# A change to a kernel

A Trainium2 kernel in Tile for eight cores. Each change is traced through the code before it is run; then its result is given, and at the end why.

## The inputs

From the reference program:

~~~python
kernel_name = 'mk_seq_postln_d1_jaxref_r8_fe4c9a'
~~~

The reference program's inputs, by name, type and shape, before any split over the cores:

~~~text
L0_attn_X: bfloat16 [32, 256, 128]
L0_attn_Wq: bfloat16 [2, 8, 128, 16]
L0_attn_Wk: bfloat16 [2, 8, 128, 16]
L0_attn_Wv: bfloat16 [2, 8, 128, 16]
L0_attn_W_G: bfloat16 [2, 128, 128]
L0_attn_W_O: bfloat16 [2, 128, 128]
L0_attn_gn_w: bfloat16 [2, 128]
L0_attn_gn_b: bfloat16 [2, 128]
L0_attn_ln1_w: bfloat16 [2, 128]
L0_attn_ln1_b: bfloat16 [2, 128]
L0_attn_ln2_w: bfloat16 [2, 128]
L0_attn_ln2_b: bfloat16 [2, 128]
L0_attn_ffn_w1: bfloat16 [2, 128, 512]
L0_attn_ffn_b1: bfloat16 [2, 512]
L0_attn_ffn_w2: bfloat16 [2, 512, 128]
L0_attn_ffn_b2: bfloat16 [2, 128]
L0_ffn_ln_g: bfloat16 [128]
L0_ffn_ln_b: bfloat16 [128]
L0_ffn_wq: bfloat16 [128, 128]
L0_ffn_wk: bfloat16 [128, 128]
L0_ffn_wv: bfloat16 [128, 128]
L0_ffn_wo: bfloat16 [128, 128]
L0_ffn_gate_w: bfloat16 [8, 128]
L0_ffn_w1: bfloat16 [8, 128, 512]
L0_ffn_b1: bfloat16 [8, 512]
L0_ffn_w2: bfloat16 [8, 512, 128]
L0_ffn_b2: bfloat16 [8, 128]
~~~

## The kernel

This version passes the check below.

~~~python
import numpy as np
import ml_dtypes
import concourse.bass as bass
from concourse import mybir
F32 = mybir.dt.float32
BF16 = mybir.dt.bfloat16
I32 = mybir.dt.int32
OP = mybir.AluOpType
AF = mybir.ActivationFunctionType
X = mybir.AxisListType.X
EPS = 1e-5
RET_BIAS = 15.0
MOE_BIAS = 0.0
RET_STEP = 0.0
DVE_NEWTON = (0, 2)
D = 128
L = 256
HEADS = 8
HD = 16
def input_shard_spec():
    c8 = ("core_a", "core_b", "hbm")
    c4 = ("core_b", "hbm")
    return {
        "L0_attn_X": (c8, None, None),
        "L0_ffn_w1": (c4, None, None),
        "L0_ffn_b1": (c4, None),
        "L0_ffn_w2": (c4, None, None),
        "L0_ffn_b2": (c4, None),
    }
def _tables():
    half = HD // 2
    pos = np.arange(L, dtype=np.float64)
    base = (np.arange(0, HD, 2, dtype=np.float64) + 0.4 * HD) / (1.4 * HD)
    sc = base[None, :] ** (pos / 512.0)[:, None]
    inv = 1.0 / 10000.0 ** (np.arange(half, dtype=np.float64) / half)
    ang = pos[:, None] * inv[None, :]
    gam = (1.0 - np.exp(np.linspace(np.log(1 / 32), np.log(1 / 64), HEADS))).astype(np.float32)
    lg = np.log(gam.astype(np.float64))
    sgn = np.tile(np.array([-1.0, 1.0]), half)
    dup = lambda t: np.repeat(t, 2, axis=-1)
    out = []
    for s, g in ((sc, 1.0), (1.0 / sc, -1.0)):
        c = dup(np.cos(ang) * s)
        n = dup(np.sin(ang) * s) * sgn[None, :]
        dec = np.exp(g * lg[:, None] * (pos - 128.0)[None, :])
        for t in (c, n):
            full = dec[:, :, None] * t[None, :, :]
            out.append(full.transpose(0, 2, 1).reshape(D, L))
    return np.stack(out, axis=1)
def _constants():
    tab = _tables()
    p = np.arange(128)
    ident = np.eye(128)
    caus = (np.arange(64)[None, :] >= (p % 64)[:, None]).astype(np.float64)
    blk = (p[None, :] // HD == p[:, None] // HD).astype(np.float64)
    perm = np.zeros((128, 2, 2, 128))
    for c in range(2):
        for q in range(128):
            perm[q, c, q % 2, 64 * c + q // 2] = 1.0
    bf = np.concatenate(
        [ident, tab.reshape(128, -1), caus, blk, perm.reshape(128, -1)], axis=1
    ).astype(ml_dtypes.bfloat16)
    m2 = np.stack([(p // HD) % 2 == 0, (p // HD) % 2 == 1], axis=1)
    m8 = np.stack([(p // 4) % 8 == j for j in range(8)], axis=1)
    f = np.concatenate([m2, m8], axis=1).astype(np.float32)
    return bf, f
PE, ACT, DVE, POOL = "pe", "act", "dve", "pool"
class Buf:
    def __init__(self, tag=None):
        self.tag, self.tile, self.first, self.last = tag, None, None, None
        self.writers, self.readers = [], []
class Op:
    def __init__(self, alts, prio, table, avail, name):
        self.alts, self.bias, self.table, self.avail, self.name = alts, prio, table, avail, name
        self.deps, self.succ, self.alloc, self.free = set(), [], [], []
        self.start = self.end = self.eng = self.skip = None
        self.cp = None
class Plan:
    SLOTS = {"A": 2, "B": 4, "pt": 6}
    SWITCH = 1.283
    EPS = 0.02
    MODE = 0.13
    PHASE = 70.0
    PEN1 = {DVE: 0.3}
    PEN2 = {ACT: 0.4}
    def __init__(self):
        self.ops = []
    def op(self, eng, dur, fn, r=(), w=(), prio=0.0, table=None, avail=0.0, after=(), name=""):
        dur = dur * (1 if eng == PE else 1)
        alts = [(eng, dur, fn)] if isinstance(eng, str) else [(e, d, fn) for e, d in eng]
        o = Op(alts, prio, table, avail, name)
        for b in r:
            o.deps.update(b.writers)
        for b in w:
            o.deps.update(b.writers)
            o.deps.update(b.readers)
        o.deps.update(after)
        o.deps.discard(None)
        for b in list(r) + list(w):
            if b.tag:
                if b.first is None:
                    b.first = o
                b.last = o
        for b in r:
            b.readers.append(o)
        for b in w:
            b.writers.append(o)
        for b in set(list(r) + list(w)):
            if b.tag:
                self.bufs = getattr(self, "bufs", [])
                if b not in self.bufs:
                    self.bufs.append(b)
        self.ops.append(o)
        return o
    @staticmethod
    def lat(a, b):
        if a == PE:
            return 0.03 if b == PE else 0.25
        if b == PE:
            return 0.2
        if a == b:
            return 0.03 if a == ACT else 0.125
        return 0.15
    def schedule(self):
        for b in self.bufs:
            b.first.alloc.append(b)
            b.last.free.append(b)
        for o in self.ops:
            for d in o.deps:
                d.succ.append(o)
        for o in reversed(self.ops):
            d = min(x[1] for x in o.alts)
            o.cp = d + max((x.cp + self.lat(o.alts[0][0], x.alts[0][0]) for x in o.succ), default=0.0)
        free = {k: [0.0] * n for k, n in self.SLOTS.items()}
        mode = [("full",)]
        clock = {PE: 0.0, ACT: 0.0, DVE: 0.0, POOL: 0.0}
        table = None
        need = {o: len(o.deps) for o in self.ops}
        ready = [o for o in self.ops if not o.deps]
        order = []
        while ready:
            cands = []
            for o in ready:
                t = o.avail
                ok = True
                cnt = {}
                for b in o.alloc:
                    cnt[b.tag] = cnt.get(b.tag, 0) + 1
                for k, n in cnt.items():
                    if len(free[k]) < n:
                        ok = False
                    else:
                        t = max(t, sorted(free[k])[n - 1])
                if not ok:
                    continue
                if o.skip is not None and o.skip.eng == DVE:
                    cands.append(((o.skip.end, None, 0.0, None, False), o))
                    continue
                best = None
                for e, d, fn in o.alts:
                    r = t
                    for p in o.deps:
                        r = max(r, p.end + self.lat(p.eng, e))
                    st = max(r, clock[e])
                    sw = e == ACT and o.table is not None and table is not None and table not in o.table
                    pen = (self.PEN1 if st < self.PHASE else self.PEN2).get(e, 0.0) if len(o.alts) > 1 else 0.0
                    if best is None or st + d + pen < key - 1e-9:
                        best, key = (st, e, d, fn, sw), st + d + pen
                    if e == PE:
                        cost = self.MODE if (o.table or ("full",)) != mode[0] else 0.0
                        best = (st + cost, e, d, fn, False)
                cands.append((best, o))
            if not cands:
                raise RuntimeError("plan deadlock")
            eff = lambda c: c[0][0] + (self.SWITCH if c[0][4] else 0.0)
            lo = min(cands, key=lambda c: eff(c))
            e = lo[0][1]
            lim = eff(lo) + self.EPS
            pool = [c for c in cands if c[0][1] == e and (eff(c) <= lim or (c[0][4] and c[0][0] <= lim and c[1].cp + c[1].bias > lo[1].cp + lo[1].bias))]
            (st, e, d, fn, sw), o = max(pool, key=lambda c: c[1].cp + c[1].bias)
            if e is None:
                e, fn = DVE, (lambda _: None)
                clock[DVE] -= 0.0
                skipped = True
            else:
                skipped = False
            if sw:
                st += self.SWITCH
            if e == ACT and o.table is not None and (table is None or table not in o.table):
                table = o.table[0]
            if e == PE:
                mode[0] = o.table or ("full",)
            o.start, o.end, o.eng, o.fn = st, st + d, e, fn
            if not skipped:
                clock[e] = o.end
            for b in o.alloc:
                free[b.tag].sort()
                free[b.tag].pop(0)
            for b in o.free:
                free[b.tag].append(o.end + 0.25)
            ready.remove(o)
            order.append(o)
            for x in o.succ:
                need[x] -= 1
                if need[x] == 0:
                    ready.append(x)
        assert len(order) == len(self.ops)
        order.sort(key=lambda o: o.start)
        return order
def kernel(tc, ins, outs):
    nc = tc.nc
    V, S, P, T = nc.vector, nc.scalar, nc.gpsimd, nc.tensor
    cb_np, cf_np = _constants()
    cb_d = nc.inline_tensor(cb_np, name="kconst_bf")
    cf_d = nc.inline_tensor(cf_np, name="kconst_f32")
    groups = [[0], [1], [2], [3]]
    with (
        tc.sbuf_pool(name="const", bufs=1) as cp,
        tc.sbuf_pool(name="work", bufs=1) as wp,
        tc.sbuf_pool(name="keep", bufs=1) as kp,
        tc.sbuf_pool(name="expp", bufs=6) as ep,
        tc.psum_pool(name="psA", bufs=2) as pa,
        tc.psum_pool(name="psB", bufs=4) as pb,
    ):
        x0 = cp.tile([128, 8, 128], BF16, name="x0")
        xd = ins["L0_attn_X"][:, :, :].rearrange("b (t p) d -> p (b t) d", p=128)
        cb = cp.tile([128, cb_np.shape[1]], BF16, name="cb")
        cf = cp.tile([128, cf_np.shape[1]], F32, name="cf")
        ident = cb[:, 0:128]
        tabs = [cb[:, 128 + 256 * i : 384 + 256 * i] for i in range(4)]
        caus = cb[:, 1152:1216]
        blk = cb[:, 1216:1344]
        perm = cb[:, 1344:1856].rearrange("p (c t q) -> p c t q", c=2, t=2)
        m2 = cf[:, 0:2]
        m8 = cf[:, 2:10]
        def load(name, src, shape, dt=BF16, eng=None):
            t = cp.tile(shape, dt, name=name)
            (eng or nc.sync).dma_start(out=t[:], in_=src)
            return t
        def loadx(g, eng):
            a, b = g[0] * 2, g[-1] * 2 + 2
            eng.dma_start(out=x0[:, a:b, :], in_=xd[:, a:b, :])
        hw = {n: cp.tile([128, 2, 128], BF16, name=n) for n in ("Wq", "Wk", "Wv")}
        def loadw(n, l, eng):
            eng.dma_start(
                out=hw[n][:, l, :].rearrange("d (h e) -> d h e", h=HEADS),
                in_=ins["L0_attn_" + n][l, :, :, :].rearrange("h d e -> d h e"),
            )
        vs = cp.tile([30, 128], BF16, name="vs")
        loadx(groups[0], nc.sync)
        nc.scalar.dma_start(out=cb[:, 0:128], in_=cb_d[:, 0:128])
        nc.scalar.dma_start(out=vs[0:2, :], in_=ins["L0_attn_ln1_w"][:, :])
        nc.scalar.dma_start(out=vs[2:4, :], in_=ins["L0_attn_ln1_b"][:, :])
        loadw("Wq", 0, nc.sync)
        loadw("Wk", 0, nc.sync)
        nc.scalar.dma_start(out=vs[4:6, :], in_=ins["L0_attn_gn_w"][:, :])
        nc.scalar.dma_start(out=vs[6:8, :], in_=ins["L0_attn_gn_b"][:, :])
        nc.sync.dma_start(out=vs[8:10, :], in_=ins["L0_attn_ln2_w"][:, :])
        nc.sync.dma_start(out=vs[10:12, :], in_=ins["L0_attn_ln2_b"][:, :])
        nc.scalar.dma_start(out=vs[12:20, :], in_=ins["L0_attn_ffn_b1"][:, :].rearrange("l (k p) -> (l k) p", p=128))
        nc.sync.dma_start(out=vs[20:28, :], in_=ins["L0_ffn_b1"][:, :].rearrange("l (k p) -> (l k) p", p=128))
        nc.sync.dma_start(out=vs[28:29, :], in_=ins["L0_ffn_ln_g"][:].unsqueeze(0))
        nc.sync.dma_start(out=vs[29:30, :], in_=ins["L0_ffn_ln_b"][:].unsqueeze(0))
        nc.scalar.dma_start(out=cb[:, 128:1856], in_=cb_d[:, 128:1856])
        loadw("Wv", 0, nc.sync)
        WG = load("WG", ins["L0_attn_W_G"][:, :, :].rearrange("l d e -> d l e"), [128, 2, 128], eng=nc.scalar)
        nc.sync.dma_start(out=cf[:], in_=cf_d[:, :])
        WO = load("WO", ins["L0_attn_W_O"][:, :, :].rearrange("l d e -> d l e"), [128, 2, 128])
        for g in groups[1:]:
            loadx(g, nc.sync)
        W1 = load("W1", ins["L0_attn_ffn_w1"][:, :, :].rearrange("l d f -> d l f"), [128, 2, 512])
        W2 = load("W2", ins["L0_attn_ffn_w2"][:, :, :].rearrange("l (k p) d -> p l k d", p=128), [128, 2, 4, 128])
        b2 = load("b2", ins["L0_attn_ffn_b2"][:, :].partition_broadcast(128), [128, 2, 128])
        for n in ("Wq", "Wk", "Wv"):
            loadw(n, 1, nc.sync)
        fw = {n: load(n, ins["L0_ffn_" + n][:, :], [128, 128]) for n in ("wq", "wk", "wv", "wo")}
        E1 = load("E1", ins["L0_ffn_w1"][:, :, :].rearrange("l d f -> d l f"), [128, 2, 512])
        E2 = load("E2", ins["L0_ffn_w2"][:, :, :].rearrange("l (k p) d -> p l k d", p=128), [128, 2, 4, 128])
        e2 = load("e2", ins["L0_ffn_b2"][:, :].partition_broadcast(128), [128, 2, 128])
        vf = cp.tile([128, 30], F32, name="vf")
        l1w, l1b, gnw, gnb, l2w, l2b = ([vf[:, 2 * i + l : 2 * i + l + 1] for l in range(2)] for i in range(6))
        b1 = vf[:, 12:20].rearrange("p (l k) -> p l k", l=2)
        e1 = vf[:, 20:28].rearrange("p (l k) -> p l k", l=2)
        lg = vf[:, 28:30]
        plan = Plan()
        OPA = plan.op
        E = {ACT: S, DVE: V, POOL: P}
        hs = {n: cp.tile([128, 2, 128], BF16, name=n + "s") for n in ("Wq", "Wk")}
        WvC = cp.tile([128, 2, 128], BF16, name="WvC")
        vm = cp.tile([128, 16], F32, name="vm")
        WOh = cp.tile([128, 2, 128], BF16, name="WOh")
        WOb = cp.tile([128, 2, 128], BF16, name="WOb")
        zero = cp.tile([128, 128], BF16, name="zero")
        W = {(n, l): Buf() for n in ("q", "k", "v", "o") for l in range(2)}
        def prep(l):
            pr = 0.0 if l == 0 else -12.0
            av = 6.0 if l == 0 else 14.0
            for n, key in (("Wq", "q"), ("Wk", "k")):
                src = hw[n][:, l, :].rearrange("d (a two) -> d a two", two=2)
                dst = hs[n][:, l, :].rearrange("d (a two) -> d a two", two=2)
                for i in range(2):
                    OPA([(DVE, 0.13), (POOL, 0.18)] if l == 0 else POOL, 0.18,
                        lambda e, dst=dst, src=src, i=i: E[e].tensor_copy(out=dst[:, :, i], in_=src[:, :, 1 - i]),
                        w=[W[key, l]], prio=pr, avail=av)
            w3 = hw["Wv"][:, l, :].rearrange("d (h e) -> d h e", h=8)
            OPA(DVE, 0.2, lambda e: V.tensor_reduce(out=vm[:, 8 * l : 8 * l + 8], in_=w3, axis=X, op=OP.add),
                w=[W["v", l]], prio=pr, avail=av + 1)
            OPA(DVE, 0.2, lambda e: V.scalar_tensor_tensor(
                out=WvC[:, l, :].rearrange("d (h e) -> d h e", h=8),
                in0=vm[:, 8 * l : 8 * l + 8].unsqueeze(2).to_broadcast([128, 8, 16]),
                scalar=-1.0 / HD, in1=w3, op0=OP.mult, op1=OP.add,
            ), w=[W["v", l]], prio=pr, avail=av + 1)
            OPA(POOL, 0.26, lambda e: P.tensor_scalar(out=WOh[:, l, :], in0=WO[:, l, :], scalar1=0.5, scalar2=1.0, op0=OP.mult, op1=OP.mult), w=[W["o", l]], prio=pr, avail=10.0)
            OPA(POOL, 0.34, lambda e: P.tensor_scalar(out=WOb[:, l, :], in0=WO[:, l, :], scalar1=gnb[l], scalar2=0.5, op0=OP.mult, op1=OP.mult), w=[W["o", l]], prio=pr, avail=10.0)
        wqh = cp.tile([128, 128], BF16, name="wqh")
        vaug = [kp.tile([128, 2 * len(g), 32, 5], BF16, name=f"vaug{gi}") for gi, g in enumerate(groups)]
        B2, ZB, VA = Buf(), Buf(), Buf()
        OPA(POOL, 0.2, lambda e: P.memset(zero[:], 0.0), w=[ZB])
        def prep2():
            OPA(POOL, 0.26, lambda e: P.tensor_scalar(out=wqh[:], in0=fw["wq"][:], scalar1=0.5, scalar2=1.0, op0=OP.mult, op1=OP.mult), w=[B2], prio=-15.0, avail=14.0)
            for gi in range(len(groups)):
                OPA(POOL, 0.25, lambda e, gi=gi: P.memset(vaug[gi][:, :, :, 4], 1.0), w=[VA], prio=-15.0)
        class Ctx:
            def __init__(self, bt):
                self.gi = bt
                self.a = 2 * bt
                self.ne = DVE if bt in DVE_NEWTON else POOL
            def t(self, tag, shape, dt=BF16, bufs=None):
                kw = {} if bufs is None else {"bufs": bufs}
                return wp.tile(shape, dt, tag=f"{tag}{self.gi}", name=f"{tag}{self.gi}", **kw)
        N, NT = 256, 2
        EXPT = ("exp",)
        GELT = ("gelu",)
        TANT = ("gelu", "exp")
        PS = {
            "A": lambda: pa.tile([128, 2, 512], F32, tag="A", name="psA"),
            "B": lambda: pb.tile([128, 512], F32, tag="B", name="psB"),
            "pt": lambda: ep.tile([128, 2, 512], BF16, tag="pt", name="pt"),
        }
        def tl(b):
            if b.tile is None:
                b.tile = PS[b.tag]()
            return b.tile
        class SB(Buf):
            def __init__(self, c, tag, shape, dt=BF16, bufs=None):
                super().__init__()
                self.mk = lambda: c.t(tag, shape, dt, bufs)
        def sb(b):
            if b.tile is None:
                b.tile = b.mk()
            return b.tile
        VF = Buf()
        pvs = Buf("B")
        OPA(PE, 0.1, lambda e: T.transpose(tl(pvs)[:].bitcast(BF16)[:, 0:30], vs[:, :], ident[0:30, 0:30]), w=[pvs], avail=5.0, prio=50)
        OPA(DVE, 0.1, lambda e: V.tensor_copy(out=vf[:], in_=tl(pvs)[:].bitcast(BF16)[:, 0:30]), r=[pvs], w=[VF], prio=50)
        def newton(c, y, ve, h, n, e, pr):
            G = V if e == DVE else P
            tiny = 0.075 if e == DVE else 0.155
            ptr = 0.085 if e == DVE else 0.24
            y0 = SB(c, "rs_y0", [128, 64], F32)
            f = lambda b: sb(b)[:].rearrange("p a b -> p (a b)")[:, 0:n] if len(sb(b).shape) == 3 else sb(b)[:, 0:n]
            OPA(e, tiny, lambda _: G.tensor_scalar(
                out=f(y0).bitcast(I32), in0=f(ve).bitcast(I32), scalar1=-0.5, scalar2=float(0x5F3759DF),
                op0=OP.mult, op1=OP.add), r=[ve], w=[y0], prio=pr)
            cur = y0
            for it in range(2):
                a = SB(c, "rs_a", [128, 64], F32)
                yo = y if it == 1 else SB(c, "rs_y1", [128, 64], F32)
                if n <= 4:
                    def st1(_, a=a, cur=cur):
                        for k in range(n):
                            yk = f(cur)[:, k : k + 1]
                            G.tensor_scalar(out=f(a)[:, k : k + 1], in0=yk, scalar1=f(h)[:, k : k + 1], scalar2=yk, op0=OP.mult, op1=OP.mult)
                    OPA(e, ptr * n, st1, r=[cur, h], w=[a], prio=pr)
                else:
                    OPA(e, tiny, lambda _, a=a, cur=cur: G.tensor_tensor(out=f(a), in0=f(cur), in1=f(cur), op=OP.mult), r=[cur], w=[a], prio=pr)
                    OPA(e, tiny, lambda _, a=a: G.tensor_tensor(out=f(a), in0=f(a), in1=f(h), op=OP.mult), r=[h], w=[a], prio=pr)
                if e == DVE:
                    OPA(e, tiny, lambda _, a=a, cur=cur, yo=yo: V.scalar_tensor_tensor(out=f(yo), in0=f(a), scalar=1.5, in1=f(cur), op0=OP.add, op1=OP.mult), r=[a, cur], w=[yo], prio=pr)
                else:
                    OPA(e, tiny, lambda _, a=a: P.tensor_scalar(out=f(a), in0=f(a), scalar1=1.5, scalar2=1.0, op0=OP.add, op1=OP.mult), w=[a], prio=pr)
                    OPA(e, tiny, lambda _, a=a, cur=cur, yo=yo: P.tensor_tensor(out=f(yo), in0=f(a), in1=f(cur), op=OP.mult), r=[a, cur], w=[yo], prio=pr)
                cur = yo
        def rsqrt(c, v, vap, n, tag, pr, eps=EPS, scale=1.0, e=None):
            e = e or c.ne
            G = V if e == DVE else P
            tiny = 0.075 if e == DVE else 0.155
            ve, h, y = SB(c, "rs_ve", [128, 64], F32), SB(c, "rs_h", [128, 64], F32), SB(c, tag, [128, 64], F32)
            OPA(e, tiny, lambda _: G.tensor_scalar(out=sb(ve)[:, 0:n], in0=vap(), scalar1=scale, scalar2=eps, op0=OP.mult, op1=OP.add), r=[v], w=[ve], prio=pr)
            OPA(e, tiny, lambda _: G.tensor_scalar(out=sb(h)[:, 0:n], in0=vap(), scalar1=-0.5 * scale, scalar2=-0.5 * eps, op0=OP.mult, op1=OP.add), r=[v], w=[h], prio=pr)
            newton(c, y, ve, h, n, e, pr)
            return y
        def ln_stats(c, src, sap, pr):
            st, mv = SB(c, "bst", [128, NT, 6], F32), SB(c, "bmv", [128, NT, 2], F32)
            for t in range(NT):
                OPA(DVE, 0.2, lambda _, t=t: V.bn_stats(out=sb(st)[:, t, :], in_=sap()[:, t, :]), r=[src], w=[st] if t == 0 else [st], prio=pr)
            def agg(_):
                for t in range(NT):
                    V.bn_aggr(out=sb(mv)[:, t, :], in_=sb(st)[:, t, :])
            OPA(DVE, 0.15, agg, r=[st], w=[mv], prio=pr)
            return mv
        def ln_norm(c, src, sap, mv, r, rap, tag, pr, d):
            dst = SB(c, tag, [128, NT, 128])
            def go(_):
                for t in range(NT):
                    V.tensor_scalar(
                        out=sb(dst)[:, t, :], in0=sap()[:, t, :], scalar1=sb(mv)[:, t, 0:1], scalar2=rap(t),
                        op0=OP.subtract, op1=OP.mult,
                    )
            OPA(DVE, d * NT, go, r=[src, mv, r], w=[dst], prio=pr)
            return dst
        def transp(src, pr, tag="B"):
            ps = Buf("B")
            def go(_):
                v = tl(ps)[:].bitcast(BF16)
                for t in range(NT):
                    T.transpose(v[:, t * 128 : t * 128 + 128], sb(src)[:, t, :], ident)
            OPA(PE, 0.22, go, r=[src], w=[ps], prio=pr)
            return ps, lambda: tl(ps)[:].bitcast(BF16)[:, 0:N]
        def affine_T(c, xn, w, b, tag, pr):
            ps, ap = transp(xn, pr)
            hT = SB(c, tag, [128, N])
            def go(e):
                if e == DVE:
                    V.tensor_scalar(out=sb(hT)[:], in0=ap(), scalar1=w, scalar2=b, op0=OP.mult, op1=OP.add)
                else:
                    S.activation(sb(hT)[:], ap(), AF.Identity, bias=b, scale=w)
            OPA([(DVE, 0.32), (ACT, 0.45)], 0, go, r=[ps, VF], w=[hT], prio=pr)
            return hT
        def layernorm_T(c, src, sap, w, b, tag, pr, stat=None, stat_ap=None):
            mv = ln_stats(c, stat or src, stat_ap or sap, pr)
            r = rsqrt(c, mv, lambda: sb(mv)[:, :, 1], NT, "lnr", pr)
            xn = ln_norm(c, src, sap, mv, r, lambda t: sb(r)[:, t : t + 1], "xn", pr, 0.223)
            return affine_T(c, xn, w, b, tag, pr)
        def evac(dst, dap, src, sap, pr, n=N):
            def go(e):
                if e == ACT:
                    S.activation(dap(), sap(), AF.Copy)
                else:
                    V.tensor_copy(out=dap(), in_=sap())
            OPA([(ACT, 0.05 + n * 0.000833), (DVE, 0.068 + n / 960.0)], 0, go, r=[src], w=[dst], prio=pr)
        def ffn(c, hT, w1, bias, w2, b2t, resid, pr, permute=False):
            gts, hs_ = [], []
            for k0 in (0, 2):
                ps = Buf("B")
                def mm(_, ps=ps, k0=k0):
                    for k in range(2):
                        T.matmul(tl(ps)[:, k * N : k * N + N], lhsT=w1[:, (k0 + k) * 128 : (k0 + k) * 128 + 128], rhs=sb(hT)[:], start=True, stop=True, skip_group_check=True)
                hs_.append(OPA(PE, 0.44, mm, r=[hT], w=[ps], prio=pr))
                gt = SB(c, f"gelu{k0}", [128, 2, N])
                for k in range(2):
                    OPA(ACT, 0.36, lambda _, ps=ps, k=k, k0=k0, gt=gt: S.activation(
                        sb(gt)[:, k, :], tl(ps)[:, k * N : k * N + N], AF.Gelu, bias=bias[:, k0 + k : k0 + k + 1], scale=1.0),
                        r=[ps, VF], w=[gt], prio=pr, table=GELT)
                gts.append(gt)
            o = Buf("B")
            o3 = lambda: tl(o)[:, 0:N].rearrange("p (t d) -> p t d", d=128)
            def second(half):
                for t in range(NT):
                    for k in range(2):
                        g = sb(gts[half])[:, k, :]
                        w = g.rearrange("p (q two) -> p two q", two=2)[:, t, :] if permute else g[:, t * 128 : t * 128 + 128]
                        T.matmul(o3()[:, t, :], lhsT=w, rhs=w2[:, 2 * half + k, :], start=False, stop=(half == 1 and k == 1), skip_group_check=True)
            def go0(_):
                T.matmul(o3(), lhsT=ident, rhs=b2t.unsqueeze(1).to_broadcast([128, NT, 128]), start=True, stop=False, skip_group_check=True)
                for _b, rap in resid:
                    rr = rap()
                    if permute:
                        for t in range(NT):
                            for ch in range(2):
                                T.matmul(o3()[:, t, :], lhsT=perm[:, ch, t, :], rhs=rr[:, ch, :], start=False, stop=False, skip_group_check=True)
                    else:
                        T.matmul(o3(), lhsT=ident, rhs=rr, start=False, stop=False, skip_group_check=True)
                second(0)
            OPA(PE, 0.22 + len(resid) * (0.44 if permute else 0.22) + 0.44, go0, r=[gts[0]] + [b for b, _ in resid], w=[o], prio=pr, after=[hs_[1]])
            OPA(PE, 0.44, lambda _: second(1), r=[gts[1]], w=[o], prio=pr)
            return o, o3
        def retention(c, l, xin, xap, pr, stat=None, stat_ap=None):
            hT = layernorm_T(c, xin, xap, l1w[l], l1b[l], "hT", pr, stat, stat_ap)
            qk = []
            for i, (n, key) in enumerate((("Wk", "k"), ("Wq", "q"))):
                q = SB(c, "rot" + n, [128, N])
                tb = cb[:, 640 - 512 * i : 1152 - 512 * i]
                ps = Buf("B")
                def mm(_, ps=ps, n=n):
                    T.matmul(tl(ps)[:, 0:N], lhsT=hw[n][:, l, :], rhs=sb(hT)[:], start=True, stop=True, skip_group_check=True)
                    T.matmul(tl(ps)[:, N : 2 * N], lhsT=hs[n][:, l, :], rhs=sb(hT)[:], start=True, stop=True, skip_group_check=True)
                OPA(PE, 0.44, mm, r=[hT, W[key, l]], w=[ps], prio=pr)
                ab = SB(c, "rotAB", [128, 512], bufs=2)
                OPA(DVE, 0.6, lambda _, ps=ps, ab=ab, tb=tb: V.tensor_tensor(out=sb(ab)[:], in0=tl(ps)[:], in1=tb, op=OP.mult), r=[ps], w=[ab], prio=pr, avail=7.0)
                OPA([(DVE, 0.2), (POOL, 0.6)], 0, lambda e, ab=ab, q=q: E[e].tensor_tensor(out=sb(q)[:], in0=sb(ab)[:, 0:N], in1=sb(ab)[:, N : 2 * N], op=OP.add), r=[ab], w=[q], prio=pr)
                qk.append(q)
            k, q = qk
            kE = SB(c, "kE", [128, 2, N])
            kEs = [Buf(), Buf()]
            for i in range(2):
                OPA([(DVE, 0.2), (POOL, 0.45)], 0, lambda e, i=i: E[e].tensor_scalar(
                    out=sb(kE)[:, i, :], in0=sb(k)[:], scalar1=m2[:, i : i + 1], scalar2=1.0, op0=OP.mult, op1=OP.mult),
                    r=[k], w=[kEs[i]], prio=pr)
            pv = Buf("B")
            def mmv(_):
                for t in range(NT):
                    T.matmul(tl(pv)[:, t * 128 : t * 128 + 128], lhsT=sb(hT)[:, t * 128 : t * 128 + 128], rhs=WvC[:, l, :], start=True, stop=True, skip_group_check=True)
            OPA(PE, 0.22, mmv, r=[hT, W["v", l]], w=[pv], prio=pr)
            v = SB(c, "v", [128, NT, 128])
            evac(v, lambda: sb(v)[:], pv, lambda: tl(pv)[:, 0:N].rearrange("p (t d) -> p t d", d=128), pr)
            pk = Buf("B")
            def trk(_):
                for t in range(NT):
                    T.transpose(tl(pk)[:].bitcast(BF16)[:, t * 128 : t * 128 + 128], sb(k)[:, t * 128 : t * 128 + 128], ident)
            OPA(PE, 0.22, trk, r=[k], w=[pk], prio=pr)
            kt = SB(c, "kt", [128, NT, 128])
            evac(kt, lambda: sb(kt)[:], pk, lambda: tl(pk)[:].bitcast(BF16)[:, 0:N].rearrange("p (t d) -> p t d", d=128), pr)
            pst = Buf("B")
            def stm(_):
                for i, (t, n) in enumerate(((0, 64), (0, 128), (1, 64))):
                    T.matmul(tl(pst)[:, i * 128 : i * 128 + 128], lhsT=sb(kt)[0:n, t, :], rhs=sb(v)[0:n, t, :], start=True, stop=True, skip_group_check=True)
            OPA(PE, 0.4, stm, r=[kt, v], w=[pst], prio=pr)
            st = SB(c, "st", [128, 3, 128])
            OPA(DVE, 0.47, lambda _: V.tensor_tensor(
                out=sb(st)[:], in0=tl(pst)[:, 0:384].rearrange("p (s d) -> p s d", s=3),
                in1=blk.unsqueeze(1).to_broadcast([128, 3, 128]), op=OP.mult), r=[pst], w=[st], prio=pr)
            pms, scs = [], []
            for gp in range(2):
                ps = Buf("A")
                def sc(_, ps=ps, gp=gp):
                    for va in range(2):
                        for t in range(NT):
                            for gg in range(2):
                                for hf in range(2):
                                    r0 = 32 * (2 * gp + gg)
                                    tok = t * 128 + hf * 64
                                    col = (va * 2 + t) * 64
                                    T.matmul(
                                        tl(ps)[64 * hf : 64 * hf + 64, gg, col : col + 64],
                                        lhsT=sb(kE)[r0 : r0 + 32, va, tok : tok + 64], rhs=sb(q)[r0 : r0 + 32, tok : tok + 64],
                                        start=True, stop=True, skip_group_check=True, tile_position=(r0, 64 * hf),
                                    )
                scs.append(OPA(PE, 0.3, sc, r=[kEs[0], kEs[1], q], w=[ps], prio=pr, table=("r32",)))
                pm = SB(c, f"pm{gp}", [128, 2, 4, 64])
                def mask(e, ps=ps, pm=pm):
                    src = tl(ps)[:, :, 0:256].rearrange("p a (c n) -> p a c n", n=64)
                    if e == DVE:
                        V.tensor_tensor(out=sb(pm)[:], in0=src, in1=caus.unsqueeze(1).unsqueeze(1).to_broadcast([128, 2, 4, 64]), op=OP.mult)
                    else:
                        S.activation(sb(pm)[:], src, AF.Copy)
                o1 = OPA([(DVE, 0.6), (ACT, 0.478)], 0, mask, r=[ps], w=[pm], prio=pr)
                def sel(_, pm=pm):
                    P.tensor_tensor(out=sb(pm)[:], in0=sb(pm)[:], in1=caus.unsqueeze(1).unsqueeze(1).to_broadcast([128, 2, 4, 64]), op=OP.mult)
                o2 = OPA(POOL, 1.1, sel, w=[pm], prio=pr)
                o2.skip = o1
                pms.append(pm)
            pg = Buf("B")
            OPA(PE, 0.22, lambda _: T.matmul(tl(pg)[:, 0:N], lhsT=WG[:, l, :], rhs=sb(hT)[:], start=True, stop=True, skip_group_check=True), r=[hT], w=[pg], prio=pr)
            th, g2 = SB(c, "th", [128, N]), SB(c, "g2", [128, N])
            OPA(ACT, 0.27, lambda _: S.activation(sb(th)[:], tl(pg)[:, 0:N], AF.Tanh, scale=0.5), r=[pg], w=[th], prio=pr, table=TANT)
            OPA(DVE, 0.335, lambda _: V.scalar_tensor_tensor(out=sb(g2)[:], in0=sb(th)[:], scalar=1.0, in1=tl(pg)[:, 0:N], op0=OP.add, op1=OP.mult), r=[th, pg], w=[g2], prio=pr)
            py = Buf("B")
            def state(_):
                y4 = tl(py)[:, 0:N]
                T.matmul(y4, lhsT=zero[:], rhs=cb[:, 0:N], start=True, stop=False, skip_group_check=True)
                T.matmul(y4[:, 128:256], lhsT=sb(q)[:, 128:256], rhs=sb(st)[:, 1, :], start=False, stop=False, skip_group_check=True)
                for t in range(NT):
                    T.matmul(
                        y4[64:128, t * 128 : t * 128 + 128], lhsT=sb(q)[:, t * 128 + 64 : t * 128 + 128], rhs=sb(st)[:, 2 * t, :],
                        start=False, stop=False, skip_group_check=True, tile_position=(0, 64),
                    )
            OPA(PE, 0.6, state, r=[st, q, ZB], w=[py], prio=pr, after=scs)
            def diag(_):
                y4 = tl(py)[:, 0:N]
                for t in range(NT):
                    for h in range(8):
                        gg, gp, va = (h // 2) % 2, h // 4, h % 2
                        for hf in range(2):
                            r0 = 64 * hf
                            T.matmul(
                                y4[r0 : r0 + 64, t * 128 + 16 * h : t * 128 + 16 * h + 16],
                                lhsT=sb(pms[gp])[r0 : r0 + 64, gg, va * 2 + t, :], rhs=sb(v)[r0 : r0 + 64, t, 16 * h : 16 * h + 16],
                                start=False, stop=True, skip_group_check=True, tile_position=(r0, r0),
                            )
            OPA(PE, 0.6, diag, r=pms + [v], w=[py], prio=pr, table=("r64",))
            sq = SB(c, "sq", [128, N], F32)
            OPA(ACT, 0.264, lambda _: S.activation(sb(sq)[:], tl(py)[:, 0:N], AF.Square), r=[py], w=[sq], prio=pr)
            ss = SB(c, "ss", [128, NT * 8], F32)
            OPA(DVE, 0.335, lambda _: V.tensor_reduce(out=sb(ss)[:], in_=sb(sq)[:].rearrange("p (a e) -> p a e", e=16), axis=X, op=OP.add), r=[sq], w=[ss], prio=pr)
            rg = rsqrt(c, ss, lambda: sb(ss)[:], NT * 8, "rg", pr, scale=1.0 / HD)
            z = SB(c, "z", [128, NT, 128])
            OPA(DVE, 0.335, lambda _: V.tensor_tensor(
                out=sb(z)[:].rearrange("p t (h e) -> p (t h) e", e=16),
                in0=tl(py)[:, 0:N].rearrange("p (a e) -> p a e", e=16), in1=sb(rg)[:, 0 : NT * 8].unsqueeze(2).to_broadcast([128, NT * 8, 16]), op=OP.mult,
            ), r=[py, rg], w=[z], prio=pr)
            pz, pzap = transp(z, pr)
            u = SB(c, "u", [128, N])
            OPA(DVE, 0.4, lambda _: V.scalar_tensor_tensor(out=sb(u)[:], in0=pzap(), scalar=gnw[l], in1=sb(g2)[:], op0=OP.mult, op1=OP.mult), r=[pz, g2, VF], w=[u], prio=pr)
            po = Buf("B")
            o3 = lambda: tl(po)[:, 0:N].rearrange("p (t d) -> p t d", d=128)
            def out(_):
                T.matmul(o3(), lhsT=ident, rhs=xap(), start=True, stop=False, skip_group_check=True)
                for t in range(NT):
                    s = slice(t * 128, t * 128 + 128)
                    T.matmul(tl(po)[:, s], lhsT=sb(g2)[:, s], rhs=WOb[:, l, :], start=False, stop=False, skip_group_check=True)
                for t in range(NT):
                    s = slice(t * 128, t * 128 + 128)
                    T.matmul(tl(po)[:, s], lhsT=sb(u)[:, s], rhs=WOh[:, l, :], start=False, stop=True, skip_group_check=True)
            OPA(PE, 0.66, out, r=[u, g2, W["o", l], xin], w=[po], prio=pr)
            x1 = SB(c, "x1", [128, NT, 128])
            evac(x1, lambda: sb(x1)[:], po, o3, pr)
            h2 = layernorm_T(c, x1, lambda: sb(x1)[:], l2w[l], l2b[l], "hT2", pr, po, o3)
            resid = [(x1, lambda: sb(x1)[:])]
            if l == 1:
                resid.append((X0, lambda: x0[:, c.a : c.a + NT, :]))
            return ffn(c, h2, W1[:, l, :], b1[:, l, :], W2[:, l, :, :], b2[:, l, :], resid, pr, l == 1)
        def softmax_pre(c, z, zap, pr):
            mv = ln_stats(c, z, zap, pr)
            e = c.ne
            G = V if e == DVE else P
            tiny = 0.075 if e == DVE else 0.155
            ve, h, rr = (SB(c, n, [128, 2, NT], F32) for n in ("ve2", "h2", "rr2"))
            for i, (m, a) in enumerate(((1.0 + EPS, EPS * EPS), (1.0, EPS))):
                OPA(e, tiny, lambda _, i=i, m=m, a=a: G.tensor_scalar(out=sb(ve)[:, i, :], in0=sb(mv)[:, :, 1], scalar1=m, scalar2=a, op0=OP.mult, op1=OP.add), r=[mv], w=[ve], prio=pr)
                OPA(e, tiny, lambda _, i=i, m=m, a=a: G.tensor_scalar(out=sb(h)[:, i, :], in0=sb(mv)[:, :, 1], scalar1=-0.5 * m, scalar2=-0.5 * a, op0=OP.mult, op1=OP.add), r=[mv], w=[h], prio=pr)
            newton(c, rr, ve, h, 2 * NT, e, pr)
            xn = ln_norm(c, z, zap, mv, rr, lambda t: sb(rr)[:, 0, t : t + 1], "xn", pr, 0.32)
            xT = affine_T(c, xn, lg[:, 0:1], lg[:, 1:2], "hT", pr)
            c.xm = ln_norm(c, z, zap, mv, rr, lambda t: sb(rr)[:, 1, t : t + 1], "xm", pr, 0.32)
            c.q, k = SB(c, "sq_q", [128, N]), SB(c, "sk", [128, N])
            for wt, d in ((fw["wk"], k), (wqh, c.q)):
                ps = Buf("B")
                OPA(PE, 0.22, lambda _, ps=ps, wt=wt: T.matmul(tl(ps)[:, 0:N], lhsT=wt[:], rhs=sb(xT)[:], start=True, stop=True, skip_group_check=True), r=[xT, B2], w=[ps], prio=pr)
                evac(d, lambda d=d: sb(d)[:], ps, lambda ps=ps: tl(ps)[:, 0:N], pr)
            kx = SB(c, "kx", [128, 8, N])
            c.kx, c.kxs = kx, [Buf() for _ in range(8)]
            for j in range(8):
                OPA([(DVE, 0.2), (POOL, 0.45)], 0, lambda e, j=j: E[e].tensor_scalar(
                    out=sb(kx)[:, j, :], in0=sb(k)[:], scalar1=m8[:, j : j + 1], scalar2=1.0, op0=OP.mult, op1=OP.mult), r=[k], w=[c.kxs[j]], prio=pr)
            pv = Buf("B")
            def mmv(_):
                for t in range(NT):
                    T.matmul(tl(pv)[:, t * 128 : t * 128 + 128], lhsT=sb(xT)[:, t * 128 : t * 128 + 128], rhs=fw["wv"][:], start=True, stop=True, skip_group_check=True)
            OPA(PE, 0.22, mmv, r=[xT], w=[pv], prio=pr)
            c.va = Buf()
            evac(c.va, lambda: vaug[c.gi][:, :, :, 0:4], pv, lambda: tl(pv)[:, 0:N].rearrange("p (t h d) -> p t h d", t=NT, d=4), pr)
        last_exp = [None]
        def attention(c, pr):
            acc = Buf("B")
            zop = OPA(PE, 0.27, lambda _: T.matmul(tl(acc)[:, 0:320], lhsT=zero[:], rhs=cb[:, 0:320], start=True, stop=False, skip_group_check=True), r=[ZB, c.kxs[0]], w=[acc], prio=pr)
            for j in range(8):
                for rp in range(2):
                    ps, pt = Buf("A"), Buf("pt")
                    def sc(_, j=j, rp=rp, ps=ps):
                        for kb in range(2):
                            for rr in range(2):
                                r0 = 32 * (2 * rp + rr)
                                T.matmul(
                                    tl(ps)[:, rr, kb * L : kb * L + L],
                                    lhsT=sb(c.kx)[r0 : r0 + 32, j, kb * 128 : kb * 128 + 128],
                                    rhs=sb(c.q)[r0 : r0 + 32, :], start=True, stop=True,
                                )
                    OPA(PE, 0.45, sc, r=[c.kxs[j], c.q], w=[ps], prio=pr, table=("r32",))
                    last_exp[0] = OPA(ACT, 0.904, lambda _, ps=ps, pt=pt: S.activation(tl(pt)[:], tl(ps)[:], AF.Exp), r=[ps], w=[pt], prio=pr, table=EXPT, after=[last_exp[0]])
                    def pvm(_, j=j, rp=rp, pt=pt):
                        for rr in range(2):
                            h = 8 * (2 * rp + rr) + j
                            for qb in range(2):
                                for kb in range(2):
                                    T.matmul(
                                        tl(acc)[:, qb * 160 + 5 * h : qb * 160 + 5 * h + 5],
                                        lhsT=tl(pt)[:, rr, kb * L + qb * 128 : kb * L + qb * 128 + 128],
                                        rhs=vaug[c.gi][:, kb, h, :], start=False, stop=(kb == 1), skip_group_check=True,
                                    )
                    OPA(PE, 0.2, pvm, r=[pt, c.va, VA], w=[acc], prio=pr)
            a4 = lambda: tl(acc)[:, 0:320].rearrange("p (a e) -> p a e", e=5)
            rc, on = SB(c, "rc", [128, 64], F32), SB(c, "on", [128, 2, 128])
            OPA(DVE, 0.5, lambda _: V.reciprocal(out=sb(rc)[:], in_=a4()[:, :, 4]), r=[acc], w=[rc], prio=pr)
            OPA(DVE, 0.335, lambda _: V.tensor_tensor(
                out=sb(on)[:].rearrange("p t (h d) -> p (t h) d", d=4), in0=a4()[:, :, 0:4],
                in1=sb(rc)[:].unsqueeze(2).to_broadcast([128, 64, 4]), op=OP.mult), r=[acc, rc], w=[on], prio=pr)
            po, pap = transp(on, pr)
            c.oT = SB(c, "oT", [128, N])
            evac(c.oT, lambda: sb(c.oT)[:], po, pap, pr)
        od = outs[0][:, :, :].rearrange("(r b) (p t) d -> b p r (t d)", r=8, p=128)
        def moe(c, pr):
            e = c.gi // 2
            ps = Buf("B")
            def mm(_):
                T.matmul(tl(ps)[:, 0:N], lhsT=fw["wo"][:], rhs=sb(c.oT)[:], start=True, stop=False, skip_group_check=True)
                for t in range(NT):
                    T.matmul(tl(ps)[:, t * 128 : t * 128 + 128], lhsT=sb(c.xm)[:, t, :], rhs=ident, start=False, stop=True, skip_group_check=True)
            OPA(PE, 0.44, mm, r=[c.oT, c.xm], w=[ps], prio=pr)
            xf = SB(c, "xf", [128, N])
            evac(xf, lambda: sb(xf)[:], ps, lambda: tl(ps)[:, 0:N], pr)
            z, zap = ffn(c, xf, E1[:, e, :], e1[:, e, :], E2[:, e, :, :], e2[:, e, :], [(c.xm, lambda: sb(c.xm)[:])], pr)
            mv = ln_stats(c, z, zap, pr)
            r = rsqrt(c, mv, lambda: sb(mv)[:, :, 1], NT, "lnr", pr, e=DVE)
            y = ln_norm(c, z, zap, mv, r, lambda t: sb(r)[:, t : t + 1], "y", pr, 0.32)
            def send(_):
                ev = kp.tile([128, 8, N], BF16, name=f"ev{c.gi}")
                with tc.collective(replica_groups=[list(range(8))], shared_outs=[ev[:]], sems=1) as cc:
                    (recv,) = cc.sems
                    inc = cc.remote_dma_broadcast_einops(
                        ev[:], sb(y)[:].rearrange("p t d -> p (t d)"), remote_sem=recv, repeat="R p f -> S p R f"
                    )
                    cc.wait_inc(recv, inc, acquire=[ev[:]])
                for hf in range(2):
                    nc.sync.dma_start(out=od[c.gi][:, 4 * hf : 4 * hf + 4, :], in_=ev[:, 4 * hf : 4 * hf + 4, :])
            OPA(POOL, 1.0, send, r=[y], prio=pr)
        X0 = Buf()
        ctxs = [Ctx(bt) for bt in range(4)]
        prep(0)
        prep(1)
        prep2()
        for c in ctxs:
            pr = RET_BIAS - RET_STEP * c.gi
            z, zap = retention(c, 0, X0, lambda c=c: x0[:, c.a : c.a + NT, :], pr)
            x2 = SB(c, "x2", [128, NT, 128])
            evac(x2, lambda x2=x2: sb(x2)[:], z, zap, pr)
            z, zap = retention(c, 1, x2, lambda x2=x2: sb(x2)[:], pr, z, zap)
            softmax_pre(c, z, zap, pr)
        for c in ctxs:
            attention(c, 0.0)
        for c in ctxs:
            moe(c, MOE_BIAS)
        with tc.manual_schedule():
            for o in plan.schedule():
                o.fn(o.eng)
~~~

## The check

Each version is built for the chip and then run in the instruction-level simulator with its race detector on. The run must end, and the outputs must be finite and agree with the reference within bounds. A version can fail by a data race, a semaphore race, a deadlock, NaN or inf, wrong values, a read of memory that it has not written, or a refusal by the build. The simulator fills memory that was never written with NaN and refuses most reads of bytes that still belong to an earlier tile. Tile gives a tile its slot at its first write; tiles of one tag take their slots in the order in which the code first writes them, while other ready work may be reordered; a deadlock over slots is found when the kernel is built.

## Change 1, to the kernel above

~~~diff
--- before.py
+++ after.py
@@ -74,6 +74,7 @@
         self.alts, self.bias, self.table, self.avail, self.name = alts, prio, table, avail, name
         self.deps, self.succ, self.alloc, self.free = set(), [], [], []
         self.start = self.end = self.eng = self.skip = None
+        self.dens = 0.9 if name not in ("acc", "accN", "diag") else 0.15
         self.cp = None
 class Plan:
     SLOTS = {"A": 2, "B": 4, "pt": 6}
@@ -83,11 +84,15 @@
     PHASE = 70.0
     PEN1 = {DVE: 0.3}
     PEN2 = {ACT: 0.4}
+    HOT = 0.55
+    FILL = 0.107
+    WINDOW = 3.0
+    COLS = 3400.0
     def __init__(self):
         self.ops = []
     def op(self, eng, dur, fn, r=(), w=(), prio=0.0, table=None, avail=0.0, after=(), name=""):
-        dur = dur * (1 if eng == PE else 1)
         alts = [(eng, dur, fn)] if isinstance(eng, str) else [(e, d, fn) for e, d in eng]
+        alts = [(e, d * self.HOT if e == PE else d, fn) for e, d, fn in alts]
         o = Op(alts, prio, table, avail, name)
         for b in r:
             o.deps.update(b.writers)
@@ -169,6 +174,7 @@
                     if e == PE:
                         cost = self.MODE if (o.table or ("full",)) != mode[0] else 0.0
                         best = (st + cost, e, d, fn, False)
+                o.slot_t = t
                 cands.append((best, o))
             if not cands:
                 raise RuntimeError("plan deadlock")
@@ -206,7 +212,37 @@
                     ready.append(x)
         assert len(order) == len(self.ops)
         order.sort(key=lambda o: o.start)
-        return order
+        return self.fill(order)
+    def fill(self, order):
+        pe = [o for o in order if o.eng == PE]
+        out, done = [], []
+        prev = 0.0
+        acc = None
+        for o in pe:
+            if o.name == "acc0":
+                acc = o
+            t = prev
+            dest = None
+            if o.alloc and o.name != "acc0":
+                dest, t = o.alloc[0], max(prev, o.slot_t)
+            elif acc is not None and prev > acc.end:
+                dest = acc.alloc[0]
+            if dest is not None:
+                while t + self.FILL <= o.start - 0.02:
+                    if sum(c for e, c in done if e > t - self.WINDOW) < self.COLS * self.WINDOW / 3.413:
+                        f = Op([(PE, self.FILL, None)], 0.0, None, 0.0, "fill")
+                        f.start, f.end, f.eng, f.dest = t, t + self.FILL, PE, dest
+                        f.fn = lambda _, d=dest, own=o.alloc and o.name != "acc0": self.dummy(d, own)
+                        out.append(f)
+                        done.append((f.end, 256))
+                    t += self.FILL
+            frac = 1.0 if o.table is None else 0.3
+            done.append((o.end, (o.end - o.start) * 2400 * frac * o.dens))
+            prev = o.end
+            if o.name == "accN":
+                acc = None
+        res = sorted(order + out, key=lambda o: o.start)
+        return res
 def kernel(tc, ins, outs):
     nc = tc.nc
     V, S, P, T = nc.vector, nc.scalar, nc.gpsimd, nc.tensor
@@ -290,7 +326,7 @@
         vm = cp.tile([128, 16], F32, name="vm")
         WOh = cp.tile([128, 2, 128], BF16, name="WOh")
         WOb = cp.tile([128, 2, 128], BF16, name="WOb")
-        zero = cp.tile([128, 128], BF16, name="zero")
+        zero = cp.tile([128, 512], BF16, name="zero")
         W = {(n, l): Buf() for n in ("q", "k", "v", "o") for l in range(2)}
         def prep(l):
             pr = 0.0 if l == 0 else -12.0
@@ -315,7 +351,7 @@
         wqh = cp.tile([128, 128], BF16, name="wqh")
         vaug = [kp.tile([128, 2 * len(g), 32, 5], BF16, name=f"vaug{gi}") for gi, g in enumerate(groups)]
         B2, ZB, VA = Buf(), Buf(), Buf()
-        OPA(POOL, 0.2, lambda e: P.memset(zero[:], 0.0), w=[ZB])
+        OPA(DVE, 0.2, lambda e: V.memset(zero[:], 0.0), w=[ZB], prio=100.0)
         def prep2():
             OPA(POOL, 0.26, lambda e: P.tensor_scalar(out=wqh[:], in0=fw["wq"][:], scalar1=0.5, scalar2=1.0, op0=OP.mult, op1=OP.mult), w=[B2], prio=-15.0, avail=14.0)
             for gi in range(len(groups)):
@@ -349,6 +385,16 @@
             if b.tile is None:
                 b.tile = b.mk()
             return b.tile
+        def dummy(b, own):
+            t = tl(b)
+            if own:
+                t = t[:, 0, 0:256] if b.tag == "A" else t[:, 0:256]
+                T.matmul(t, lhsT=zero[:, 0:128], rhs=zero[:, 0:256], start=True, stop=True, skip_group_check=True)
+            else:
+                T.matmul(t[:, 320:512], lhsT=zero[:, 0:128], rhs=zero[:, 0:192], start=False, stop=False, skip_group_check=True)
+        plan.dummy = dummy
+        warm = Buf("B")
+        OPA(PE, 0.1, lambda _: dummy(warm, True), r=[ZB], w=[warm], avail=4.5)
         VF = Buf()
         pvs = Buf("B")
         OPA(PE, 0.1, lambda e: T.transpose(tl(pvs)[:].bitcast(BF16)[:, 0:30], vs[:, :], ident[0:30, 0:30]), w=[pvs], avail=5.0, prio=50)
@@ -558,7 +604,7 @@
             py = Buf("B")
             def state(_):
                 y4 = tl(py)[:, 0:N]
-                T.matmul(y4, lhsT=zero[:], rhs=cb[:, 0:N], start=True, stop=False, skip_group_check=True)
+                T.matmul(y4, lhsT=zero[:, 0:128], rhs=zero[:, 0:N], start=True, stop=False, skip_group_check=True)
                 T.matmul(y4[:, 128:256], lhsT=sb(q)[:, 128:256], rhs=sb(st)[:, 1, :], start=False, stop=False, skip_group_check=True)
                 for t in range(NT):
                     T.matmul(
@@ -578,7 +624,7 @@
                                 lhsT=sb(pms[gp])[r0 : r0 + 64, gg, va * 2 + t, :], rhs=sb(v)[r0 : r0 + 64, t, 16 * h : 16 * h + 16],
                                 start=False, stop=True, skip_group_check=True, tile_position=(r0, r0),
                             )
-            OPA(PE, 0.6, diag, r=pms + [v], w=[py], prio=pr, table=("r64",))
+            OPA(PE, 0.6, diag, r=pms + [v], w=[py], prio=pr, table=("r64",), name="diag")
             sq = SB(c, "sq", [128, N], F32)
             OPA(ACT, 0.264, lambda _: S.activation(sb(sq)[:], tl(py)[:, 0:N], AF.Square), r=[py], w=[sq], prio=pr)
             ss = SB(c, "ss", [128, NT * 8], F32)
@@ -643,7 +689,7 @@
         last_exp = [None]
         def attention(c, pr):
             acc = Buf("B")
-            zop = OPA(PE, 0.27, lambda _: T.matmul(tl(acc)[:, 0:320], lhsT=zero[:], rhs=cb[:, 0:320], start=True, stop=False, skip_group_check=True), r=[ZB, c.kxs[0]], w=[acc], prio=pr)
+            zop = OPA(PE, 0.27, lambda _: T.matmul(tl(acc)[:, 0:320], lhsT=zero[:, 0:128], rhs=zero[:, 0:320], start=True, stop=False, skip_group_check=True), r=[ZB, c.kxs[0]], w=[acc], prio=pr, name="acc0")
             for j in range(8):
                 for rp in range(2):
                     ps, pt = Buf("A"), Buf("pt")
@@ -668,7 +714,7 @@
                                         lhsT=tl(pt)[:, rr, kb * L + qb * 128 : kb * L + qb * 128 + 128],
                                         rhs=vaug[c.gi][:, kb, h, :], start=False, stop=(kb == 1), skip_group_check=True,
                                     )
-                    OPA(PE, 0.2, pvm, r=[pt, c.va, VA], w=[acc], prio=pr)
+                    OPA(PE, 0.2, pvm, r=[pt, c.va, VA], w=[acc], prio=pr, name="accN" if j == 7 and rp == 1 else "acc")
             a4 = lambda: tl(acc)[:, 0:320].rearrange("p (a e) -> p a e", e=5)
             rc, on = SB(c, "rc", [128, 64], F32), SB(c, "on", [128, 2, 128])
             OPA(DVE, 0.5, lambda _: V.reciprocal(out=sb(rc)[:], in_=a4()[:, :, 4]), r=[acc], w=[rc], prio=pr)
~~~

### Trace

1. Hunks in order.
- `Op.dens`: a scalar used only by the filler's accounting.
- `Plan` constants; each PE duration is multiplied by `HOT`, so planned start times and the emission order of every engine can change.
- `o.slot_t = t`: a number per candidate.
- `fill`: inserts extra PE ops targeting `o.alloc[0]` (PSUM tags A, B) or the current `acc` bank.
- `zero` grows from [128,128] to [128,512] bf16, and its memset moves from POOL to DVE with prio 100.
- `dummy`, `plan.dummy`, `warm`: a new tag-B tile and matmuls from `zero`.
- `state` and `acc0`: rhs becomes `zero[:, 0:N]` or `zero[:, 0:320]`.
- Names "diag", "acc0", "acc", "accN".

2. Python legality. `Op([(PE, self.FILL, None)], 0.0, None, 0.0, "fill")` supplies the five constructor arguments. `f.start`, `f.end`, `f.eng` and `f.fn` are set, which is all the emission loop `o.fn(o.eng)` uses. `plan.dummy` is an instance attribute, so `self.dummy(d, own)` passes two arguments to `def dummy(b, own)`. It is assigned before `plan.schedule()`. The lambda binds `d` and `own` as defaults, and `own` evaluates to `[]`, `False` or `True`, so truthiness is right. Skipped ops take `continue` before `o.slot_t`, but those are POOL `sel` ops; every PE op gets the attribute on the pass that selects it.

3. Who writes `zero` before the first reader? The memset has avail 0 and prio 100. At time 0 the ready DVE ops also include `bn_stats` on `x0` with prio 15. The `bn_stats` path is longer only by the distance from the layer-0 norm to `state`, on the order of ten microseconds, against 85 of bias. The memset is therefore first on DVE at start 0.0. `warm` has avail 4.5 and depends on ZB. A fill before the first PE op would start at `max(prev, o.slot_t)`, and `slot_t` begins at `o.avail`, so at 4.5 or later. All 512 columns are memset, and `zero[:, 0:320]` fits. Read-after-write is then tracked because the write is emitted first.

4. Values. `state` formerly multiplied zeros by `cb[:, 0:N]`; zeros times zeros give the same 0, with start=True over the same 256 columns. `acc0` likewise covers 320. Shapes match: lhsT [128,128], rhs [128,256] or [128,320], outputs under 512 fp32, one bank. No PSUM operand is read by PE.

5. Own fills. Take an op with a gap: prev end 20.0, `slot_t` 20.1, start 20.6. Fills start at 20.1, 20.207, 20.314, 20.421; the last ends 20.528 ≤ 20.58. The next would end 20.635 and is refused. All write `t[:, 0, 0:256]` or `t[:, 0:256]` with start=True, stop=True. Does the owner overwrite them? Every allocating op's first matmul uses start=True, or is a transpose, which overwrites. In `ffn`, `go0` starts with the bias matmul over `o3()`; in `py`, `state` starts with start=True. The zero-region rule of the Trainium skill (PSUM) clears the bank's bits, so nothing of the fill is added to the owner's sums. Closed.

6. Does a fill claim its slot too early? The free list entry is `o.end + 0.25` of the last user, and `t >= slot_t`. The sort by start therefore puts the last user ahead of the fill. All first users of A and B are PE ops, and the fills for `o` sit between the preceding PE op and `o`, so the order of first writes within A and B is unchanged by filling. `pt` is allocated by ACT and read by PE, so `o.alloc` of a PE op never contains it.

7. One weakness: `b.last` is last by creation, not by time. For `po`, the x1 `evac` is created before the `bn_stats` reads; an evac starting over 0.25 after the second `bn_stats` ends would follow a new owner in the order. Can this close a cycle? The evac needs only `po`. A cycle would need an op ahead of it on ACT or DVE that depends on a PE op behind the claim. The same bookkeeping governed the unfilled plan, but filling and `HOT` move claims to the front of gaps. `ln_norm` needs both that evac and the Newton chain, so the evac's slack is limited; the exact times are not derivable by hand. This remains a modest residual risk.

8. Can the new durations deadlock the planner? `py` and the `ffn` output finish without another B: `py` awaits `diag`, whose score tiles were allocated through `after=scs`; `ffn` output awaits gelus allocated through `after=[hs_[1]]`. Four accumulators could hold all four B slots, but their `pvm` needs only A and `pt`. Exps are chained in context order. `warm` has first equal to last, so its slot returns at once. No cycle appears among these.

9. Fills into `acc`. The branch is `elif acc is not None and prev > acc.end`. On the trip for `acc0`, `acc = o`, and prev is not past its end: no fill. On the next PE op, prev equals `acc.end`, so strict comparison refuses again. Middle trip: a score op allocates A, so it uses its own tile; a `pvm` allocates nothing, so fills go to `t[:, 320:512]`. Last trip: fills precede `accN`, then `acc = None`. If context 1's `acc0` comes before context 0's `accN`, fills go to context 1's bank, then stop; a finished bank is never targeted.

10. Are columns 320 to 511 a read of stale data, with start=False? `acc0` has start=True over 128 partitions, and the skill's PSUM page says the whole 2 KiB bank's bits are cleared. The first fill there overwrites, and later ones add 0. Columns 0 to 319 keep their bits, since no fill uses start=True on this bank. `a4` reads only 0:320. Fills do not touch live sums.

11. Bank conflicts. Fills and owners are all on PE, where matmuls complete in program order. Row tiles are the exception the skill warns of: the warning concerns different row tiles of one tiling mode in one bank. A fill is a full 128-row matmul, not another 32-row tile; within `sc` the two row tiles still use separate banks `rr` or `gg`. DVE and ACT readers of the former occupant are ordered by slot release. A read of `acc` by `rc` comes after `accN`, and all fills to that bank come before it.

12. SBUF tags with bufs=1 under a changed order: `hT`, `v`, `kt`, `xn` and `rs_*` are per context, and each next first write depends through the context's chain on readers of the previous one. `rs_a` of iteration 1 depends on `rs_y1`, which read `rs_a`. `rotAB` has two slots for two tensors per layer. Closed. `zero` grows by 768 bytes per partition, a small amount.

13. Weighing: the riskiest new access is the start=False fill at `t[:, 320:512]`, closed by `acc0`'s start=True and the strict `prev > acc.end`. Early slot claims are closed by `t = max(prev, o.slot_t)`, with the small residue of step 7. No certain fault was found, so the forecast is a pass, with a build deadlock as the main alternative.

Verdict before the run: it passes the check (chance of passing: 75 in 100).

### Result

The version passed the check.

## Why change 1 passed

A near version deadlocked:

~~~text
concourse.bass_interp.DeadlockException: Deadlock detected!
Tile psB_2471 (needed by I-2472, InstMatmult from kernel.py::453) is waiting for a slot of tag 'B' of pool 'psB' (bufs=4); all of that tag's slots are held by psB_2133, psB_2307, psB_2424, psB_2466.
If the tiles on a line above must be live at the same time, raise bufs= for their tag or give some of them another tag.
Core 0, ins I-2473, InstMatmult from kernel.py::453 deadlocked waiting for instruction I-2472, InstMatmult from kernel.py::453 to start in instruction I-2473
Core 0, ins I-2474, InstMatmult from kernel.py::671 deadlocked waiting for instruction I-2473, InstMatmult from kernel.py::453 to start in instruction I-2474
[cut]
~~~

From that version to this one (the hunks that bear on the fault; 9 others are left out):

~~~diff
--- before.py
+++ after.py
@@ -75,7 +75,8 @@
         self.deps, self.succ, self.alloc, self.free = set(), [], [], []
         self.start = self.end = self.eng = self.skip = None
+        self.dens = 0.9 if name not in ("acc", "accN", "diag") else 0.15
         self.cp = None
 class Plan:
-    SLOTS = {"B": 12, "pt": 6}
+    SLOTS = {"A": 2, "B": 4, "pt": 6}
     SWITCH = 1.283
     EPS = 0.02
@@ -146,6 +151,5 @@
                 cnt = {}
                 for b in o.alloc:
-                    tg = "B" if b.tag == "A" else b.tag
-                    cnt[tg] = cnt.get(tg, 0) + (2 if b.tag == "A" else 1)
+                    cnt[b.tag] = cnt.get(b.tag, 0) + 1
                 for k, n in cnt.items():
                     if len(free[k]) < n:
@@ -196,12 +201,8 @@
                 clock[e] = o.end
             for b in o.alloc:
-                tg = "B" if b.tag == "A" else b.tag
-                for _ in range(2 if b.tag == "A" else 1):
-                    free[tg].sort()
-                    free[tg].pop(0)
+                free[b.tag].sort()
+                free[b.tag].pop(0)
             for b in o.free:
-                tg = "B" if b.tag == "A" else b.tag
-                for _ in range(2 if b.tag == "A" else 1):
-                    free[tg].append(o.end + 0.25)
+                free[b.tag].append(o.end + 0.25)
             ready.remove(o)
             order.append(o)
@@ -212,5 +213,35 @@
         assert len(order) == len(self.ops)
         order.sort(key=lambda o: o.start)
-        return order
+        return self.fill(order)
+    def fill(self, order):
+        pe = [o for o in order if o.eng == PE]
+        out, done = [], []
+        prev = 0.0
+        acc = None
+        for o in pe:
+            if o.name == "acc0":
+                acc = o
+            t = prev
+            dest = None
+            if o.alloc and o.name != "acc0":
+                dest, t = o.alloc[0], max(prev, o.slot_t)
+            elif acc is not None and prev > acc.end:
+                dest = acc.alloc[0]
+            if dest is not None:
+                while t + self.FILL <= o.start - 0.02:
+                    if sum(c for e, c in done if e > t - self.WINDOW) < self.COLS * self.WINDOW / 3.413:
+                        f = Op([(PE, self.FILL, None)], 0.0, None, 0.0, "fill")
+                        f.start, f.end, f.eng, f.dest = t, t + self.FILL, PE, dest
+                        f.fn = lambda _, d=dest, own=o.alloc and o.name != "acc0": self.dummy(d, own)
+                        out.append(f)
+                        done.append((f.end, 256))
+                    t += self.FILL
+            frac = 1.0 if o.table is None else 0.3
+            done.append((o.end, (o.end - o.start) * 2400 * frac * o.dens))
+            prev = o.end
+            if o.name == "accN":
+                acc = None
+        res = sorted(order + out, key=lambda o: o.start)
+        return res
 def kernel(tc, ins, outs):
     nc = tc.nc
~~~

The likeliest break was slot accounting on PSUM tag B, because `warm` adds a B tile, fills move first writes earlier and `HOT` can reorder them. The code's rule: the planner may place a first write only where its own free list has an entry. This version keeps `SLOTS = {"A": 2, "B": 4, "pt": 6}`, the same counts as `tc.psum_pool(name="psA", bufs=2)` and `tc.psum_pool(name="psB", bufs=4)`, and takes entries with `free[b.tag].pop(0)`. Fills into an op's own tile start at `max(prev, o.slot_t)`, so none claims a tile before its planned slot, and a fill for a B owner adds no extra tile.

The near version returned `order` unfilled, used `SLOTS = {"B": 12, "pt": 6}` and mapped "A" to two B units. Such a plan may hold more than four B tiles: two live A tiles still leave eight units. Its message shows the result: `psB_2471` waits while `psB_2133`, `psB_2307`, `psB_2424` and `psB_2466` hold all slots of `bufs=4`. The rule broken there comes from the message: five tiles of one tag cannot be live in four slots. That version's pool lines are not among the differing lines; the message itself gives `bufs=4`. Which holder's release was stuck behind the waiting matmul is not shown. The deadlock gave no program, so nothing reached a chip.

The trace in hindsight. The forecast was right. Steps 5 and 6 carried it: own fills are overwritten where the owner writes, and they wait for `slot_t`. That the planner's B holders can finish is shown by the pass, not by step 8. Steps 9 and 10 close the value risk in the `acc` bank.

The number in step 12 stands: "`zero` grows by 768 bytes per partition" is 384 extra columns × 2 bytes. Step 9's "Middle trip" holds in code, since `pvm` passes `w=[acc]` but `acc.first` is `acc0`. Step 3 is false where it puts every fill before the first PE op at 4.5 or later: the transposes made by `transp` have avail 0, so their `slot_t` can be 0.0. The memset still comes first if it starts at 0.0, because `sorted(order + out, ...)` is stable and `order` stands before `out`. Step 8 is false where it says that the accumulators' `pvm` needs only A and `pt`: `pvm` reads `c.va` and the scores read `c.q`, which come from the tag-B tiles `pv` and `ps`, while `acc0` waits only for ZB and `c.kxs[0]`. The dependencies alone do not rule out four accumulators ahead of those tiles.

Step 7's doubt over `b.last` by creation order rested on planned times not worked out; the pass settles that no build deadlock arises here. Step 3's layer distance was an estimate; the race-free run agrees.

To carry over. When a hand-made plan fixes the order of first writes, check that its slot counts equal each pool's `bufs` per tag, and that inserted early writes start no sooner than the owner's planned slot time.
